# Second attention's value product widened to all 128 partitions, Pool clearing of the probability buffers after the expert layer, and an earlier load and split of the last layer's weights

A Trainium2 kernel in raw Bass, reviewed for correctness before it was run.

## The reference

~~~python
import numpy as np
import jax
import jax.numpy as jnp
def _softmax(x, axis=-1):
    return jax.nn.softmax(x, axis=axis)
def _gelu(x):
    return jax.nn.gelu(x, approximate=True)
def _silu(x):
    return jax.nn.silu(x)
def _sigmoid(x):
    return jax.nn.sigmoid(x)
def _layernorm(x, axis=-1, eps=1e-05):
    m = jnp.mean(x, axis=axis, keepdims=True)
    v = jnp.var(x, axis=axis, keepdims=True)
    return (x - m) / jnp.sqrt(v + eps)
def _scatter_add(tgt, idx, src, axis=0):
    return tgt.at[idx].add(src)
def _segment_sum(src, seg, n):
    return jax.ops.segment_sum(src, seg, n)
kernel_name = 'mk_flamingo_gated_d2_seqx_r4_624281'
def setup_inputs(seed: int=0):
    np.random.seed(seed)
    _w = jnp.asarray
    def _rec_inputs():
        import jax
        import jax.numpy as jnp
        _rk = jax.random.key(seed)
        x = -1.394e-06 + 0.9999 * jax.random.normal(jax.random.fold_in(_rk, 1), (2, 1024, 256), jnp.float32)
        _lenS = 1024 - jax.random.randint(jax.random.fold_in(_rk, 7), (2,), 0, max(1, 1024 // 4) + 1, jnp.int32)
        _lenS2 = 77 - jax.random.randint(jax.random.fold_in(_rk, 8), (2,), 0, max(1, 77 // 4) + 1, jnp.int32)
        _ctx_1024P = jax.random.normal(jax.random.fold_in(_rk, 11), (2, 16, 256), jnp.float32)
        _ctx_1024c = jax.random.dirichlet(jax.random.fold_in(_rk, 511), 0.3 * jnp.ones((16,), jnp.float32), (2, 77))
        _ctx_1024t = jnp.einsum('bsk,bkd->bsd', _ctx_1024c, _ctx_1024P)
        _ctx_1024t = _ctx_1024t * jax.lax.rsqrt(jnp.mean(jnp.square(_ctx_1024t)) + 1e-12) * 0.953939
        ctx_1024 = -0.000292821 + 1.00034 * (_ctx_1024t + 0.3 * jax.random.normal(jax.random.fold_in(_rk, 611), (2, 77, 256), jnp.float32))
        _g = jax.random.normal(jax.random.fold_in(_rk, 9001), (2, 2), jnp.float32)
        _g = jnp.sign(_g) * jnp.maximum(jnp.abs(_g), 1.0) + (_g == 0) * 1.0
        g_xattn = _g[0]
        g_ffn = _g[1]
        return (x, ctx_1024, g_xattn, g_ffn)
    x, ctx_1024, g_xattn, g_ffn = _rec_inputs()
    def _L0_xattn_setup():
        import jax, jax.numpy as jnp
        import numpy as np
        B, N, T = (2, 512, 512)
        ENC, DEC, HID = (256, 256, 256)
        HEADS = 16
        DH = HID // HEADS
        HALF = DH // 2
        LAMBDA_INIT = 0.8
        key = jax.random.key(seed)
        ks = jax.random.split(key, 9)
        s = 0.02
        return {'encoder_feature': jax.random.normal(ks[0], (B, N, ENC), jnp.float32), 'decoder_feature': jax.random.normal(ks[1], (B, T, DEC), jnp.float32), 'Wq': jax.random.normal(ks[2], (HID, DEC), jnp.float32) * s, 'Wk': jax.random.normal(ks[3], (HID, ENC), jnp.float32) * s, 'Wv': jax.random.normal(ks[4], (HID, ENC), jnp.float32) * s, 'lambda_q1': jax.random.normal(ks[5], (HALF,), jnp.float32) * 0.1, 'lambda_q2': jax.random.normal(ks[6], (HALF,), jnp.float32) * 0.1, 'lambda_k1': jax.random.normal(ks[7], (HALF,), jnp.float32) * 0.1, 'lambda_k2': jax.random.normal(ks[8], (HALF,), jnp.float32) * 0.1}
    _L0_xattn_all = _L0_xattn_setup()
    _L0_xattn_in = {k: v for k, v in _L0_xattn_all.items() if k in ('Wq', 'Wk', 'Wv', 'lambda_q1', 'lambda_q2', 'lambda_k1', 'lambda_k2')}
    del _L0_xattn_all
    def _L0_ffn_setup():
        import jax, jax.numpy as jnp
        import numpy as np
        D_MODEL = 256
        D_FF = 1024
        N_ZONES = 8
        TOP_K = 3
        ROUTER_H = 64
        BATCH = 16
        SEQ = 512
        key = jax.random.key(seed)
        ks = jax.random.split(key, 8)
        s = lambda *dims: 1.0 / np.sqrt(dims[-2] if len(dims) > 1 else dims[-1])
        x = jax.random.normal(ks[0], (BATCH, SEQ, D_MODEL), dtype=jnp.float32)
        W1 = jax.random.normal(ks[1], (D_MODEL, ROUTER_H), dtype=jnp.float32) / np.sqrt(D_MODEL)
        b1 = jnp.zeros((ROUTER_H,), dtype=jnp.float32)
        W2 = jax.random.normal(ks[2], (ROUTER_H, N_ZONES), dtype=jnp.float32) / np.sqrt(ROUTER_H)
        b2 = jnp.zeros((N_ZONES,), dtype=jnp.float32)
        Wa = jax.random.normal(ks[3], (N_ZONES, D_MODEL, D_FF), dtype=jnp.float32) / np.sqrt(D_MODEL)
        Wb = jax.random.normal(ks[4], (N_ZONES, D_FF, D_MODEL), dtype=jnp.float32) / np.sqrt(D_FF)
        return {'x': x, 'W1': W1, 'b1': b1, 'W2': W2, 'b2': b2, 'Wa': Wa, 'Wb': Wb}
    _L0_ffn_all = _L0_ffn_setup()
    _L0_ffn_in = {k: v for k, v in _L0_ffn_all.items() if k in ('W1', 'b1', 'W2', 'b2', 'Wa', 'Wb')}
    del _L0_ffn_all
    def _L1_xattn_setup():
        import jax, jax.numpy as jnp
        import numpy as np
        N_HEAD = 16
        D_MODEL = 256
        D_K = D_MODEL // N_HEAD
        def _split_heads(x, B):
            return x.reshape(B, -1, N_HEAD, D_K).transpose(0, 2, 1, 3)
        key = jax.random.key(seed)
        ks = jax.random.split(key, 7)
        B, S = (4, 512)
        scale = 1.0 / np.sqrt(D_MODEL)
        return {'Q': jax.random.normal(ks[0], (B, S, D_MODEL), jnp.float32), 'K': jax.random.normal(ks[1], (B, S, D_MODEL), jnp.float32), 'V': jax.random.normal(ks[2], (B, S, D_MODEL), jnp.float32), 'Wq': jax.random.normal(ks[3], (D_MODEL, D_MODEL), jnp.float32) * scale, 'bq': jnp.zeros((D_MODEL,), jnp.float32), 'Wo': jax.random.normal(ks[4], (D_MODEL, D_MODEL), jnp.float32) * scale, 'bo': jnp.zeros((D_MODEL,), jnp.float32)}
    _L1_xattn_all = _L1_xattn_setup()
    _L1_xattn_in = {k: v for k, v in _L1_xattn_all.items() if k in ('Wq', 'bq', 'Wo', 'bo')}
    del _L1_xattn_all
    def _L1_ffn_setup():
        import jax, jax.numpy as jnp
        import numpy as np
        DIM = 256
        HIDDEN = 768
        SCALE = 1.0 / 127.0
        def _dequant(w_int, dtype):
            return w_int.astype(dtype) * jnp.asarray(SCALE, dtype)
        key = jax.random.key(seed)
        k_x, k_g, k_u, k_d = jax.random.split(key, 4)
        x = jax.random.normal(k_x, (4, 512, DIM), dtype=jnp.float32)
        w_gate = jax.random.randint(k_g, (HIDDEN, DIM), -127, 128, dtype=jnp.int32)
        w_up = jax.random.randint(k_u, (HIDDEN, DIM), -127, 128, dtype=jnp.int32)
        w_down = jax.random.randint(k_d, (DIM, HIDDEN), -127, 128, dtype=jnp.int32)
        return {'x': x, 'w_gate': w_gate, 'w_up': w_up, 'w_down': w_down}
    _L1_ffn_all = _L1_ffn_setup()
    _L1_ffn_in = {k: v for k, v in _L1_ffn_all.items() if k in ('w_gate', 'w_up', 'w_down')}
    del _L1_ffn_all
    return {'x': x, 'ctx_1024': ctx_1024, 'g_xattn': g_xattn, 'g_ffn': g_ffn, 'L0_xattn_Wq': _L0_xattn_in['Wq'], 'L0_xattn_Wk': _L0_xattn_in['Wk'], 'L0_xattn_Wv': _L0_xattn_in['Wv'], 'L0_xattn_lambda_q1': _L0_xattn_in['lambda_q1'], 'L0_xattn_lambda_q2': _L0_xattn_in['lambda_q2'], 'L0_xattn_lambda_k1': _L0_xattn_in['lambda_k1'], 'L0_xattn_lambda_k2': _L0_xattn_in['lambda_k2'], 'L0_ffn_W1': _L0_ffn_in['W1'], 'L0_ffn_b1': _L0_ffn_in['b1'], 'L0_ffn_W2': _L0_ffn_in['W2'], 'L0_ffn_b2': _L0_ffn_in['b2'], 'L0_ffn_Wa': _L0_ffn_in['Wa'], 'L0_ffn_Wb': _L0_ffn_in['Wb'], 'L1_xattn_Wq': _L1_xattn_in['Wq'], 'L1_xattn_bq': _L1_xattn_in['bq'], 'L1_xattn_Wo': _L1_xattn_in['Wo'], 'L1_xattn_bo': _L1_xattn_in['bo'], 'L1_ffn_w_gate': _L1_ffn_in['w_gate'], 'L1_ffn_w_up': _L1_ffn_in['w_up'], 'L1_ffn_w_down': _L1_ffn_in['w_down']}
def reference(x, ctx_1024, g_xattn, g_ffn, L0_xattn_Wq, L0_xattn_Wk, L0_xattn_Wv, L0_xattn_lambda_q1, L0_xattn_lambda_q2, L0_xattn_lambda_k1, L0_xattn_lambda_k2, L0_ffn_W1, L0_ffn_b1, L0_ffn_W2, L0_ffn_b2, L0_ffn_Wa, L0_ffn_Wb, L1_xattn_Wq, L1_xattn_bq, L1_xattn_Wo, L1_xattn_bo, L1_ffn_w_gate, L1_ffn_w_up, L1_ffn_w_down):
    import jax
    import jax.numpy as jnp
    def _L0_xattn_ref(encoder_feature, decoder_feature, Wq, Wk, Wv, lambda_q1, lambda_q2, lambda_k1, lambda_k2):
        import jax, jax.numpy as jnp
        import numpy as np
        B, N, T = (2, 512, 512)
        ENC, DEC, HID = (256, 256, 256)
        HEADS = 16
        DH = HID // HEADS
        HALF = DH // 2
        LAMBDA_INIT = 0.8
        b, n, _ = encoder_feature.shape
        _, t, _ = decoder_feature.shape
        hid = Wq.shape[0]
        dh = hid // HEADS
        half = dh // 2
        q = decoder_feature @ Wq.T
        k = encoder_feature @ Wk.T
        v = encoder_feature @ Wv.T
        q = q.reshape(b, t, 2 * HEADS, half).transpose(0, 2, 1, 3)
        k = k.reshape(b, n, 2 * HEADS, half).transpose(0, 2, 1, 3)
        v = v.reshape(b, n, HEADS, dh).transpose(0, 2, 1, 3)
        lam = jnp.exp(jnp.sum(lambda_q1 * lambda_k1)) - jnp.exp(jnp.sum(lambda_q2 * lambda_k2)) + LAMBDA_INIT
        scale = 1.0 / jnp.sqrt(jnp.float32(half))
        att = jax.nn.softmax(jnp.einsum('bhtd,bhnd->bhtn', q, k) * scale, axis=-1)
        att = att.reshape(b, HEADS, 2, t, n)
        att = att[:, :, 0] - lam * att[:, :, 1]
        out = jnp.einsum('bhtn,bhnd->bhtd', att, v)
        return out.transpose(0, 2, 1, 3).reshape(b, t, hid)
    def _L0_ffn_ref(x, W1, b1, W2, b2, Wa, Wb):
        import jax, jax.numpy as jnp
        import numpy as np
        D_MODEL = 256
        D_FF = 1024
        N_ZONES = 8
        TOP_K = 3
        ROUTER_H = 64
        BATCH = 16
        SEQ = 512
        pooled = x.mean(axis=1)
        h = jnp.tanh(pooled @ W1 + b1)
        logits = h @ W2 + b2
        probs = jax.nn.softmax(logits, axis=-1)
        top_p, top_i = jax.lax.top_k(probs, TOP_K)
        top_w = top_p / top_p.sum(axis=-1, keepdims=True)
        onehot = jax.nn.one_hot(top_i, N_ZONES, dtype=x.dtype)
        w = jnp.einsum('bk,bke->be', top_w, onehot)
        zone_outputs = jnp.zeros_like(x)
        for e in range(N_ZONES):
            z = jax.nn.gelu(x @ Wa[e]) @ Wb[e]
            zone_outputs = zone_outputs + z * w[:, e, None, None]
        return x + zone_outputs
    def _L1_xattn_ref(Q, K, V, Wq, bq, Wo, bo):
        import jax, jax.numpy as jnp
        import numpy as np
        N_HEAD = 16
        D_MODEL = 256
        D_K = D_MODEL // N_HEAD
        def _split_heads(x, B):
            return x.reshape(B, -1, N_HEAD, D_K).transpose(0, 2, 1, 3)
        B = Q.shape[0]
        q = _split_heads(Q @ Wq + bq, B)
        k = _split_heads(K @ Wq + bq, B)
        v = _split_heads(V @ Wq + bq, B)
        scores = jnp.einsum('bhqd,bhkd->bhqk', q, k) / jnp.sqrt(jnp.asarray(D_K, q.dtype))
        attn = jax.nn.softmax(scores, axis=-1)
        out = jnp.einsum('bhqk,bhkd->bhqd', attn, v)
        out = out.transpose(0, 2, 1, 3).reshape(B, -1, D_MODEL)
        return out @ Wo + bo
    def _L1_ffn_ref(x, w_gate, w_up, w_down):
        import jax, jax.numpy as jnp
        import numpy as np
        DIM = 256
        HIDDEN = 768
        SCALE = 1.0 / 127.0
        def _dequant(w_int, dtype):
            return w_int.astype(dtype) * jnp.asarray(SCALE, dtype)
        wg = _dequant(w_gate, x.dtype)
        wu = _dequant(w_up, x.dtype)
        wd = _dequant(w_down, x.dtype)
        gate = jnp.einsum('bsd,hd->bsh', x, wg)
        up = jnp.einsum('bsd,hd->bsh', x, wu)
        h = jax.nn.silu(gate) * up
        return jnp.einsum('bsh,dh->bsd', h, wd)
    x = x + jnp.tanh(g_xattn[0]) * _L0_xattn_ref(ctx_1024, _layernorm(x, axis=-1), L0_xattn_Wq, L0_xattn_Wk, L0_xattn_Wv, L0_xattn_lambda_q1, L0_xattn_lambda_q2, L0_xattn_lambda_k1, L0_xattn_lambda_k2)
    x = x + jnp.tanh(g_ffn[0]) * _L0_ffn_ref(_layernorm(x, axis=-1), L0_ffn_W1, L0_ffn_b1, L0_ffn_W2, L0_ffn_b2, L0_ffn_Wa, L0_ffn_Wb)
    x = x + jnp.tanh(g_xattn[1]) * _L1_xattn_ref(_layernorm(x, axis=-1), ctx_1024, ctx_1024, L1_xattn_Wq, L1_xattn_bq, L1_xattn_Wo, L1_xattn_bo)
    x = x + jnp.tanh(g_ffn[1]) * _L1_ffn_ref(_layernorm(x, axis=-1), L1_ffn_w_gate, L1_ffn_w_up, L1_ffn_w_down)
    return x
_drawn_inputs = setup_inputs
def setup_inputs(seed=0):
    import zlib
    import numpy as np
    out = dict(_drawn_inputs(seed))
    spreads = {'g_ffn': (-1.0, 0.2),
     'L0_ffn_b1': (0.0, 0.1),
     'L0_ffn_b2': (0.0, 0.1),
     'L1_xattn_bq': (0.0, 0.1),
     'L1_xattn_bo': (0.0, 0.1)}
    factors = {'L0_xattn_Wq': 8.0,
     'L0_xattn_Wk': 8.0,
     'L0_xattn_lambda_q1': 8.0,
     'L0_xattn_lambda_q2': 8.0,
     'L0_xattn_lambda_k1': 8.0,
     'L0_xattn_lambda_k2': 6.589}
    for name, (base, spread) in spreads.items():
        noise = np.random.default_rng([zlib.crc32(name.encode()), seed]).standard_normal(out[name].shape)
        drawn = base * np.exp(spread * noise) if base else spread * noise
        out[name] = jnp.asarray(drawn.astype(out[name].dtype))
    for name, factor in factors.items():
        out[name] = (out[name] * factor).astype(out[name].dtype)
    return out
~~~

## The kernel before

This version passed the check below.

Parts that the change does not touch are left out, as marked.

~~~python
from contextlib import ExitStack
import concourse.bass as bass
from concourse import mybir
F32 = mybir.dt.float32
F32R = mybir.dt.float32r
I32 = mybir.dt.int32
U32 = mybir.dt.uint32
ALU = mybir.AluOpType
ACT = mybir.ActivationFunctionType
AX_X = mybir.AxisListType.X
P = 128
B, T, D, S = 2, 1024, 256, 77
NT = 512
J = B * T // NT
TT = NT // P
KC = D // P
G = D // 32
HEADS = (32, 16)
NS = tuple(h // G for h in HEADS)
DV = 16
SCALE = (8 ** -0.5, 16 ** -0.5)
LAMBDA_INIT = 0.8
EPS = 1e-5
NZ, TOPK, RH, FF = 8, 3, 64, 1024
FC = FF // P
Z = B * TOPK
HID = 768
HC = HID // P
DEQ = 1.0 / 127.0
ATT0, FFN0, ATT1, FFN1 = range(4)
SMALL = 13
LAG = 2
ROWS = 96
WIDE = 64
BOTH = (0, 1, 6, 7)
# ... lines 36 to 80 left out
def plan():
    def units(a):
        return 8 if a == 0 else 4
    def maxima(a, j, c):
        half = units(a) // 2
        return [("max", a, j, t, c * half + u) for t in range(TT) for u in range(half)]
    def norm(stage, j):
        return [("stats", stage, j, t) for t in range(TT)] + [("norm", stage, j)]
    def norm_in(side, at, stage, j, gap, turn_gap):
        for i, step in enumerate(norm(stage, j)):
            side.setdefault(at + i // 2, []).append(step)
        side.setdefault(at + 2 + gap, []).append(("scale", stage, j))
        side.setdefault(at + 2 + gap + turn_gap, []).append(("turn", stage, j))
    def keys(a, first, last):
        return [("keys", a, i) for i in range(first, last)]
    def moves(a, j):
        return [("q_move", a, j, c) for c in range(KC)]
    steps = norm(ATT0, 0) + [("weights_split", 1), ("weights_split", 0), ("scale", ATT0, 0), ("turn", ATT0, 0)]
    steps += keys(0, 0, 1) + [("query", 0, 0)] + moves(0, 0) + norm(ATT0, 1) + keys(0, 1, 3) + [("heads", 0, 0)]
    first, second = maxima(0, 0, 0), maxima(0, 0, 1)
    steps += [("scale", ATT0, 1)] + first[:6] + [("turn", ATT0, 1)] + first[6:] + [("coefficients",)] + keys(0, 3, 5)
    steps += [("negmax", 0, 0, 0), ("query", 0, 1), ("q_move", 0, 1, 0)] + second[:10]
    left = []
    for j in range(J):
# ... lines 105 to 108 left out
        if j + 1 < J:
            fillers.append((maxima(0, j + 1, 0), 6, 12))
            side.setdefault(12, []).append(("negmax", 0, j + 1, 0))
            side.setdefault(6 if j else 3, []).append(("q_move", 0, j + 1, 1))
            if j == 0:
                side.setdefault(12, []).append(("heads", 0, 1))
# ... lines 115 to 118 left out
        if j:
            norm_in(side, 4, FFN0, j - 1, 2, 2)
            side.setdefault(9, []).append(("residual", j - 1))
        if j + 2 < J:
            norm_in(side, 8, ATT0, j + 2, 2, 2)
            side.setdefault(15, []).extend([("query", 0, j + 2), ("q_move", 0, j + 2, 0)])
        if j == 2:
            side.setdefault(12, []).append(("route", 0, 0))
            side.setdefault(13, []).extend([("route", 0, 1), ("zone_load", 0)])
            side.setdefault(5, []).append(("wo_split",))
        if j == 3:
# ... lines 130 to 135 left out
    for z in range(Z - 1):
        for f in range(FC):
            side.setdefault(per * z + FC + f + LAG, []).append(("zone_split", z + 1, f))
        if z + 2 < Z:
            side.setdefault(per * z + FC + FC - 1 + LAG, []).extend([("zone_load", z + 2), ("zone_load2", z + 2)])
    for f in range(FC // 2, FC):
        side.setdefault(f - FC // 2, []).append(("zone_split", 0, f))
    side.setdefault(1, []).extend(norm(FFN0, 3))
    side.setdefault(3, []).append(("scale", FFN0, 3))
    side.setdefault(5, []).extend([("turn", FFN0, 3), ("residual", 3)])
    side.setdefault(12, []).append(("route", 1, 0))
    side.setdefault(13, []).append(("route", 1, 1))
    for j in range(3):
        end = per * (TOPK * (j // 2) + TOPK - 1) + FC * (j % 2 + 1) - 1
        side.setdefault(end + LAG, []).append(("evac", FFN0, j))
        side.setdefault(end + LAG + 1, []).append(("out", FFN0, j))
    b1 = per * TOPK
    norm_in(side, b1 + 2, ATT1, 0, 1, 2)
    side.setdefault(b1 + 9, []).extend([("query", 1, 0)] + moves(1, 0))
    norm_in(side, b1 + 8, ATT1, 1, 1, 2)
    side.setdefault(b1 + 16, []).extend([("query", 1, 1)] + moves(1, 1))
    for j in range(2):
        for c in range(KC):
            at = b1 + 14 + 14 * j + 7 * c
            spread(side, maxima(1, j, c), at, at + 6)
            side.setdefault(at + 7, []).append(("negmax", 1, j, c))
    side.setdefault(b1 + 43, []).extend(norm(ATT1, 2))
    side.setdefault(b1 + 45, []).append(("scale", ATT1, 2))
    side.setdefault(b1 + 47, []).append(("turn", ATT1, 2))
    steps += weave([("zone", s) for s in range(per * Z)], side)
    steps += [("zone_end",), ("evac", FFN0, 3), ("query", 1, 2), ("out", FFN0, 3)]
    for j in range(J):
        side, fillers = {}, []
        if j == 0:
            side.setdefault(0, []).extend(norm(ATT1, 3))
            side.setdefault(5, []).extend([("ffn_load", 0), ("ffn_load", 1)])
            side.setdefault(2, []).append(("scale", ATT1, 3))
            side.setdefault(4, []).append(("turn", ATT1, 3))
            side.setdefault(3, []).append(("q_move", 1, 2, 0))
            side.setdefault(7, []).append(("q_move", 1, 2, 1))
        if j == 1:
            side.setdefault(1, []).append(("ffn_split", 0, 0))
            side.setdefault(3, []).append(("ffn_split", 0, 1))
            side.setdefault(4, []).append(("ffn_load", 2))
            side.setdefault(5, []).append(("query", 1, 3))
            side.setdefault(6, []).extend([("q_move", 1, 3, 0), ("ffn_split", 1, 0)])
            side.setdefault(7, []).append(("ffn_split", 1, 1))
            fillers += [(maxima(1, 2, 0), 0, 3), (maxima(1, 2, 1), 4, 7)]
            side.setdefault(4, []).append(("negmax", 1, 2, 0))
            side.setdefault(7, []).append(("negmax", 1, 2, 1))
        if j == 2:
            side.setdefault(0, []).append(("q_move", 1, 3, 1))
            side.setdefault(1, []).append(("ffn_split", 2, 0))
            side.setdefault(3, []).append(("ffn_split", 2, 1))
            fillers += [(maxima(1, 3, 0), 1, 5), (maxima(1, 3, 1), 5, 8)]
            side.setdefault(5, []).append(("negmax", 1, 3, 0))
        if j == 3:
            side.setdefault(0, []).append(("negmax", 1, 3, 1))
        if j:
            side.setdefault(5, []).append(("turn_mix", j - 1))
            side.setdefault(7, []).append(("project", j - 1))
        if j > 1:
            norm_in(side, 0, FFN1, j - 2, 1, 1)
        steps += attention_tile(1, j, side, fillers, left)
    steps += attention_end(left)
    steps += norm(FFN1, 2)
    side = {0: [("scale", FFN1, 2)], 1: [("turn", FFN1, 2)], 3: [("turn_mix", 3)], 5: [("project", 3)],
            6: norm(FFN1, 3), 8: [("scale", FFN1, 3)], 10: [("turn", FFN1, 3)]}
    for j in range(J - 1):
        side.setdefault(HC * (j + 1) - 1 + LAG, []).append(("evac", FFN1, j))
        side.setdefault(HC * (j + 1) + LAG, []).append(("out", FFN1, j))
    steps += weave([("gated", s) for s in range(HC * J)], side)
    steps += [("gated_end",), ("evac", FFN1, 3), ("out", FFN1, 3)]
    return steps
def slots_of(step):
    kind = step[0]
    n = {"turn": KC, "query": KC, "max": 1, "negmax": 1, "route": 1, "out": 2, "turn_mix": KC,
         "project": 2, "keys": 1}.get(kind, 0)
    return [step + (i,) for i in range(n)]
def flamingo(nc, x, ctx_t, g_x, g_f, wq0, wk0, wv0, lq1, lq2, lk1, lk2, w1, b1, w2, b2, wa, wb,
             wq1, bq, bq_c, bq_g, wo, bo, wg, wu, wd, ident_in, pick_in, out):
    PLAN = plan()
    order, aux, seen = {}, {}, {}
    home, uses, turn_now, banks, lent = {}, [0, 0, 0], 0, 3, []
# ... lines 220 to 235 left out
    LENT = [[key for key in lent if key in before], [key for key in lent if key not in before]]
    ctx = ExitStack()
    with ctx:
# ... lines 239 to 248 left out
        X = place("X", [P, J * TT, D], F32)
        XN = place("XN", [P, TT, D], F32)
        XH = place("XH", [P, J, KC, NT], F32R)
        XL = place("XL", [P, J, KC, NT], F32R)
        QH = place("QH", [P, KC, NT], F32R)
        QL = place("QL", [P, KC, NT], F32R)
        QG = [place(f"QG{i}", [P, G, NT], F32R) for i in range(2)]
# ... lines 256 to 259 left out
        KALL = [KA0, KA1]
        KA = [k[:, 0:B * h * S].rearrange("p (b h n) -> p b h n", b=B, h=h) for k, h in zip(KALL, HEADS)]
        KT1 = place("KT1", [P, G, B * S], F32R)
        VALL = [place(f"V{a}", [P, B * D // DV * (DV + 1) + 32 - DV - 1], F32) for a in range(2)]
        V = [v[:, 0:B * D // DV * (DV + 1)].rearrange("p (b h d) -> p b h d", b=B, h=D // DV) for v in VALL]
        p_at = top[0]
        PB = [place(f"PB{i}", [P, 2, NT], F32) for i in range(2)]
        o_at = top[0]
        O = [place(f"O{i}", [P, 8, TT, 32], F32) for i in range(2)]
        MIX = place("MIX", [P, TT, D], F32)
        YS = place("YS", [P, KC, NT], F32)
# ... lines 271 to 275 left out
        NM = place("NM", [P, 2, TT, HEADS[0]], F32)
        NMT = place("NMT", [32 + HEADS[0] // 2, NT], F32R)
        ident = place("ident", [P, P], F32)
        pick = place("pick", [P, sum(NS)], F32)
        BOG = place("BOG", [P, D], F32)
        CF = place("CF", [P, HEADS[0]], F32)
        TG = place("TG", [P, 5], F32)
        GIN = place("GIN", [P, 4], F32)
        LAM2 = place("LAM2", [P, 6], F32)
        BQC = place("BQC", [P, KC], F32)
        BQD = place("BQD", [P, G], F32)
        ST = place("ST", [P, TT, 6], F32)
        MV = place("MV", [P, TT, 2], F32)
        RSTD = place("RSTD", [P, 4, TT], F32)
        AB = place("AB", [P, 2, TT], F32)
        NHALF = place("NHALF", [P, TT], F32)
        RZ = place("RZ", [P, 2, 8, TT], F32)
        POOLED = place("POOLED", [P, KC, J], F32)
        RHID = place("RHID", [RH, 2], F32)
# ... lines 295 to 298 left out
        RT = place("RT", [P, 6, 8], F32)
        RI = place("RI", [P, B, 8], U32)
        WK = place("WK", [P, B, TOPK], F32)
        big = top[0]
        WSA = place("WSA", [P, KC, FF], F32)
        WSB = place("WSB", [P, FC, D], F32)
        split_at = top[0]
        WAH = place("WAH", [P, KC, FF], F32R)
        WAL = place("WAL", [P, KC, FF], F32R)
        WBH = place("WBH", [P, FC, D], F32R)
        WBL = place("WBL", [P, FC, D], F32R)
# ... lines 310 to 313 left out
        WDH = place("WDH", [P, KC, G, 3, 32], F32R)
        WDL = place("WDL", [P, KC, G, 3, 32], F32R)
        WVH = place("WVH", [P, KC, D], F32R)
        WVL = place("WVL", [P, KC, D], F32R)
        CH = place("CH", [P, KC, B * S], F32R)
        CL = place("CL", [P, KC, B * S], F32R)
        CR = place("CR", [P, KC, B * S], F32)
        WOR = place("WOR", [P, KC, D], F32)
        assert top[0] <= pb3_at, top[0]
        top[0] = big
        WKR = place("WKR", [P, KC, D], F32)
        WVR = place("WVR", [P, KC, D], F32)
        WQR = place("WQR", [P, KC, D], F32)
        WQ1R = place("WQ1R", [P, KC, D], F32)
        BQR = place("BQR", [P, D], F32)
        BOR = place("BOR", [P, D], F32)
        LAM = place("LAM", [P, 4, 8], F32)
        pb_at = split_at - 8 * NT
        assert top[0] <= pb_at
        KT = [KT0, KT1]
# ... lines 334 to 336 left out
        WOH = at("WOH", [P, KC, D], F32R, wq_at)
        WOL = at("WOL", [P, KC, D], F32R, wq_at + 2048)
        HH = [at(f"HH{i}", [P, NT], F32R, p_at + 2048 * i) for i in range(2)]
        HL = [at(f"HL{i}", [P, NT], F32R, p_at + 4096 + 2048 * i) for i in range(2)]
        HF = [at(f"HF{i}", [P, NT], F32, ka_at + 4 * (B * HEADS[1] * S + WIDE) + 2048 * i) for i in range(2)]
        SG = [at(f"SG{i}", [P, NT], F32, qg1_at + 2048 * i) for i in range(2)]
        top[0] = big
        WI = [place(f"WI{i}", [P, KC * HID], I32) for i in range(2)]
        WGH = place("WGH", [P, KC, HID], F32R)
        WGL = place("WGL", [P, KC, HID], F32R)
        WUH = place("WUH", [P, KC, HID], F32R)
        WUL = place("WUL", [P, KC, HID], F32R)
        WNH = place("WNH", [P, HC, D], F32R)
        WNL = place("WNL", [P, HC, D], F32R)
        assert top[0] <= 229368, top[0]
        SC = ctx.enter_context(nc.psum_tensor("SC", [P, 2, 2, NT], F32))
        PV = ctx.enter_context(nc.psum_tensor("PV", [P, 2, NT], F32))
        AUX = ctx.enter_context(nc.psum_tensor("AUX", [P, 2, NT], F32))
        def sem(name):
            return ctx.enter_context(nc.semaphore(name))
# ... lines 357 to 390 left out
        def query_moved(eng, n, c):
            eng.wait_ge(q_moved[n % 2][c], 16 * sum(6 if m in BOTH else 12 for m in range(n % 2, n + 1, 2)))
            if n in BOTH:
                eng.wait_ge(pool_moved[n][c], 16 * 6)
# ... lines 395 to 405 left out
        def unit(a, j, u):
            return (J * units[0] if a else 0) + units[a] * j + u
        def probs(n):
            return PB[n % 4] if n % 4 < 2 else PB2[0 if n < A0_UNITS else 1][n % 4 - 2]
        def oct_of(a, j, o):
            return unit(a, j, 0) // 4 + o
        A0_UNITS, ALL_UNITS = unit(1, 0, 0), unit(1, J, 0)
        PER = 2 * FC
        ZSTEPS, GSTEPS = PER * Z, HC * J
        NORMS = [s for s in PLAN if s[0] == "norm"]
        OUTS = [s for s in PLAN if s[0] == "out"]
        EVACS = [s for s in PLAN if s[0] == "evac"]
# ... lines 418 to 421 left out
        def _(sp):
# ... lines 423 to 433 left out
            for step in PLAN:
# ... lines 435 to 467 left out
                elif kind == "zone_load2":
                    z = step[1]
                    if z == 0:
                        sp.wait_ge(pv_done, A0_UNITS // 2)
                    second = wb[bass.ds(e, 1)].rearrange("a (f p) n -> p (a f) n", p=P)
                    sp.dma_start(WSB[:, FC // 2:FC, :], second[:, FC // 2:FC, :]).then_inc(late_in, 16)
                elif kind == "ffn_load":
                    i = step[1]
                    sp.wait_ge(y_done, ZSTEPS)
                    sp.wait_ge(zsplit_done, FC * Z)
                    if i == 2:
# ... lines 479 to 488 left out
        def _(pool):
# ... lines 490 to 502 left out
            pool.memset(NHALF[:, :], -0.5).then_inc(pool_set, 1)
            for v in VALL:
                pool.memset(v[:, :], 0.0).then_inc(pool_set, 1)
            pool.wait_ge(pool_set, 3)
# ... lines 507 to 517 left out
            for step in PLAN:
                kind = step[0]
                if kind == "norm":
                    n = order[step]
                    pool.wait_ge(var_ready, n + 1)
                    pool.tensor_tensor(RSTD[:, 1, :], RSTD[:, 0, :], NHALF[:, :], ALU.pow).then_inc(pool_step, 1)
                    chain += 1
                    pool.wait_ge(pool_step, chain)
                    pool.tensor_tensor(RSTD[:, 3, :], RSTD[:, 2, :], RSTD[:, 1, :], ALU.mult).then_inc(rstd_ready, 1)
                elif kind == "residual":
                    j = step[1]
                    pool.wait_ge(gates_done, 1)
                    pool.wait_ge(xn_ready, order["norm", FFN0, j] + 1)
                    pool.tensor_scalar(AB[:, 0, :], RSTD[:, 1, :], TG[:, 2:3], 1.0, ALU.mult, ALU.add).then_inc(pool_step, 1)
                    pool.tensor_scalar(AB[:, 1, :], RSTD[:, 3, :], TG[:, 2:3], 1.0, ALU.mult, ALU.mult).then_inc(pool_step, 1)
# ... lines 533 to 540 left out
                    ins.then_inc(added, 1)
                elif kind == "q_move" and J * step[1] + step[2] in BOTH:
                    _, a, j, c = step
                    n = J * a + j
                    if n >= 2:
                        pool.wait_ge(sc_ready, unit((n - 2) // J, (n - 2) % J, 0) + units[(n - 2) // J] * (c + 1) // KC)
                    used(pool, ("query", a, j, c))
                    for r in range(2, 4):
                        for q, src in enumerate((QH, QL, QH)):
                            pool.dma_start(QG[n % 2][32 * q:32 * q + 32, 4 * c + r, :].bitcast(F32),
                                           src[32 * r:32 * r + 32, c, :].bitcast(F32)).then_inc(pool_moved[n][c], 16)
                elif kind == "weights_split" and step[1] == 2:
                    pool.wait_ge(split_hi, 5)
                    lo_part(WQ1L[:, :, :], WQ1R[:, :, :], WQ1H[:, :, :]).then_inc(split1_done, 1)
                    pool.wait_ge(split_hi, 6)
                    for c in range(KC):
                        lo_part(WDL[:, c, :, :, :],
                                WQ1R[:, c, :].rearrange("p (g r) -> p g r", r=32).unsqueeze(2).to_broadcast([P, G, 3, 32]),
                                WDH[:, c, :, :, :]).then_inc(split1_done, 1)
                elif kind == "weights_split" and step[1] == 0:
                    for dst, src in small:
                        pool.dma_start(dst, src).then_inc(small_in, 16)
                    pool.wait_ge(rstd_ready, 1)
                    for buffer in PB + PB2[0]:
                        pool.memset(buffer[64:P, :, :], 0.0).then_inc(pb_set, 1)
                    pool.wait_ge(pb_set, 4)
                elif kind == "mix":
                    _, a, j, o = step
                    n = oct_of(a, j, o)
                    part = O[n % 2]
                    rz = RZ[:, n % 2, :, :]
                    xj = X[:, TT * j:TT * (j + 1), :]
                    pool.wait_ge(rz_ready, n + 1)
                    if a == 1:
                        if o == 0:
                            pool.tensor_tensor(xj, xj, BOG[:, :].unsqueeze(1).to_broadcast([P, TT, D]),
                                               ALU.add).then_inc(pool_step, 1)
                            chain += 1
                            if j:
                                filled(pool, ("turn_mix", j - 1, KC - 1))
                        pool.wait_ge(pool_step, chain)
                        pool.tensor_tensor(MIX[:, :, P * o:P * (o + 1)].rearrange("p t (h d) -> p h t d", d=DV),
                                           part[:, :, :, 0:DV], rz.unsqueeze(3).to_broadcast([P, 8, TT, DV]),
                                           ALU.mult).then_inc(mixed, 1)
                        continue
                    pool.tensor_tensor(rz, rz, CF[:, 0:8].unsqueeze(2).to_broadcast([P, 8, TT]), ALU.mult).then_inc(pool_step, 1)
                    chain += 1
                    pool.wait_ge(pool_step, chain)
# ... lines 589 to 599 left out
        def _(act):
# ... lines 601 to 607 left out
            def gated_hi(s):
                act.wait_ge(hf_ready, s + 1)
                if s >= 2:
                    act.wait_ge(gy_done, s - 1)
                act.activation(HH[s % 2][:, :], HF[s % 2][:, :], copy).then_inc(ghh_ready, 1)
            for step in PLAN:
                kind = step[0]
# ... lines 615 to 622 left out
                elif kind == "weights_split":
# ... lines 624 to 626 left out
                    act.activation(WVH[:, :, :], WVR[:, :, :], copy).then_inc(split_hi, 1)
                elif kind == "turn":
                    _, stage, j = step
                    for c in range(KC):
                        filled(act, step + (c,))
                        pooled = {"accum_out": POOLED[:, c, j:j + 1]} if stage == FFN0 else {}
                        act.activation(XH[:, j, c, :], bank(step + (c,)), copy, **pooled).then_inc(hi_ready, 1)
                elif kind == "scale":
                    _, stage, j = step
                    n = order[step]
                    act.wait_ge(rstd_ready, n + 1)
                    if n:
                        filled(act, ("turn",) + NORMS[n - 1][1:] + (KC - 1,))
                    for t in range(TT):
                        ins = act.activation(XN[:, t, :], X[:, TT * j + t, :], ident_f, scale=RSTD[:, 1, t:t + 1],
                                             bias=RSTD[:, 3, t:t + 1])
                    ins.then_inc(xn_ready, 1)
# ... lines 644 to 672 left out
                        act.activation(QH[:, c, :], bank(step + (c,)), ident_f if a else copy, **bias).then_inc(qh_ready, 1)
                elif kind == "negmax":
                    _, a, j, c = step
                    n = J * a + j
                    filled(act, step + (0,))
                    if n:
                        for g in range(G // KC * c, G // KC * (c + 1)):
                            act.wait_ge(m_moved[(n - 1) % 2][g], 16 * ((n - 1) // 2 + 1))
                    n_heads = HEADS[a] // KC
                    act.activation(NMT[32 * c:32 * c + n_heads, :], bank(step + (0,))[0:n_heads, :], copy).then_inc(frees(step + (0,)), 1)
                elif kind == "attend":
                    _, a, j, u = step
                    n = unit(a, j, u)
                    if n == A0_UNITS:
                        filled(act, ("out", FFN0, J - 1, 1))
                    act.wait_ge(sc_ready, n + 1)
                    if n == 0:
                        act.wait_ge(pb_set, 4)
                    if n >= 4:
                        act.wait_ge(pv_done, (n - 4) // 2 + 1)
                    if a == 1 and n < A0_UNITS + 4:
                        act.wait_ge(y_done, ZSTEPS)
                    act.activation(probs(n)[0:S, :, :], SC[0:S, n % 2, :, :], ACT.Exp, scale=SCALE[a]).then_inc(exp_done, 1)
                elif kind == "wo_split":
                    act.wait_ge(wo_in, 32)
                    filled(act, ("query", 0, J - 1, KC - 1))
                    act.activation(WOH[:, :, :], WOR[:, :, :], copy).then_inc(wo_hi, 1)
                elif kind == "route" and step[2] == 0:
                    b = step[1]
                    key = step + (0,)
                    filled(act, key)
                    act.activation(RHID[:, b:b + 1], bank(key)[0:RH, 0:1], ACT.Tanh, bias=B1[:, :],
                                   scale=1.0 / T).then_inc(frees(key), 1)
                elif kind == "route":
                    b = step[1]
                    act.wait_ge(r_max, b + 1)
                    act.activation(RT[:, 3, :], RT[:, 0, :], ACT.Exp, bias=RT[:, 2, 0:1],
                                   accum_out=RT[:, 2, 1:2]).then_inc(r_exp, 1)
                elif kind == "zone_split":
                    _, z, f = step
                    act.wait_ge(zone_in, 32 * (z + 1))
                    if f >= FC // 2:
                        act.wait_ge(late_in, 16 * (z + 1))
                    if z:
                        act.wait_ge(y_done, PER * (z - 1) + FC + f + 1)
                    else:
                        filled(act, ("keys", 1, 4, 0))
# ... lines 720 to 722 left out
                    act.activation(WBH[:, f, :], WSB[:, f, :], copy,
                                   scale=WK[:, z // TOPK, z % TOPK:z % TOPK + 1]).then_inc(zsplit_hi, 1)
                elif kind == "zone":
                    s = step[1]
                    act.wait_ge(h_ready, s + 1)
                    if s >= 2:
                        act.wait_ge(hl_ready, s - 1)
                    else:
                        act.wait_ge(sc_ready, A0_UNITS)
                    act.activation(HF[s % 2][:, :], PV[:, s % 2, :], ACT.Gelu_apprx_tanh)
                    if s >= 2:
                        act.wait_ge(y_done, s - 1)
                    else:
                        act.wait_ge(pv_done, A0_UNITS // 2)
                    act.activation(HH[s % 2][:, :], PV[:, s % 2, :], ACT.Gelu_apprx_tanh).then_inc(act_done, 1)
                elif kind == "zone_end":
                    act.wait_ge(r_done, B)
                    act.activation(RT[:, 3, 0:1], RT[:, 3, 0:1], ACT.Exp)
                elif kind == "evac":
# ... lines 742 to 745 left out
                    if stage == FFN0:
                        act.wait_ge(y_done, zone_end_of(j))
                    for c in range(KC):
                        if stage == FFN1:
                            act.wait_ge(gy_done if c else gy_half, HC * (j + 1) if c else j + 1)
                        if stage == FFN0:
                            ins = act.activation(YS[:, c, :], SC[:, j % 2, c, :], copy)
                        else:
                            ins = act.activation(YS[:, c, :], PV[:, c, :], copy, scale=TG[:, 4:5])
                    ins.then_inc(ys_ready, 1)
                elif kind == "turn_mix":
                    for c in range(KC):
                        filled(act, step + (c,))
                        act.activation(XH[:, step[1], c, :], bank(step + (c,)), copy).then_inc(mix_hi, 1)
                elif kind == "ffn_split":
                    _, i, h = step
                    act.wait_ge(ffn_in[i], 16)
                    dst, src, rows = ffn_half(i, h)
                    act.activation(dst[0][:, rows, :], src, copy).then_inc(fsplit_hi, 1)
                elif kind == "gated":
                    s = step[1]
# ... lines 767 to 769 left out
                    else:
                        act.wait_ge(sc_ready, ALL_UNITS)
                    act.activation(SG[s % 2][:, :], SC[:, s % 2, 0, :], ACT.Silu, scale=DEQ).then_inc(silu_done, 1)
                    if s:
                        gated_hi(s - 1)
# ... lines 775 to 777 left out
        def _(dve):
# ... lines 779 to 816 left out
            for step in PLAN:
# ... lines 818 to 891 left out
                elif kind == "heads":
# ... lines 893 to 898 left out
                    else:
                        dve.wait_ge(sc_ready, A0_UNITS)
                    keys_by_head(a, b)
                elif kind == "query":
# ... lines 903 to 956 left out
                elif kind == "zone_split":
                    _, z, f = step
                    cols = slice(P * f, P * (f + 1))
                    dve.wait_ge(zsplit_hi, 2 * (FC * z + f) + 1)
                    lo_part(WAL[:, :, cols], WSA[:, :, cols], WAH[:, :, cols])
                    dve.wait_ge(zsplit_hi, 2 * (FC * z + f) + 2)
                    if z == 0 and f == FC // 2:
                        dve.wait_ge(pv_done, A0_UNITS // 2)
                    dve.scalar_tensor_tensor(WBL[:, f, :], WSB[:, f, :], WK[:, z // TOPK, z % TOPK:z % TOPK + 1],
                                             WBH[:, f, :].bitcast(F32), ALU.mult, ALU.subtract).then_inc(zsplit_done, 1)
                elif kind == "zone":
                    s = step[1]
                    dve.wait_ge(act_done, s + 1)
                    if s >= 2:
                        dve.wait_ge(y_done, s - 1)
                    else:
                        dve.wait_ge(pv_done, A0_UNITS // 2)
                    lo_part(HL[s % 2][:, :], HF[s % 2][:, :], HH[s % 2][:, :]).then_inc(hl_ready, 1)
                elif kind == "out":
                    _, stage, j = step
# ... lines 977 to 989 left out
                elif kind == "project":
                    j = step[1]
                    for i in range(2):
# ... lines 993 to 995 left out
                        dve.scalar_tensor_tensor(xi, bank(key).rearrange("p (t d) -> p t d", t=2), TG[:, 1:2], xi,
                                                 ALU.mult, ALU.add).then_inc(frees(key), 1)
                elif kind == "ffn_split":
                    _, i, h = step
                    dve.wait_ge(fsplit_hi, 2 * i + h + 1)
                    dst, src, rows = ffn_half(i, h)
                    lo_part(dst[1][:, rows, :], src, dst[0][:, rows, :]).then_inc(fsplit_done, 1)
                elif kind in ("gated", "gated_end"):
                    s = step[1] if kind == "gated" else GSTEPS
# ... lines 1005 to 1012 left out
                    if s:
                        dve.wait_ge(ghh_ready, s)
                        if s >= 3:
                            dve.wait_ge(gy_done, s - 2)
                        lo_part(HL[(s - 1) % 2][:, :], HF[(s - 1) % 2][:, :], HH[(s - 1) % 2][:, :]).then_inc(ghl_ready, 1)
        @block.tensor
        def _(pe):
            def fill(key):
                n, earlier = home[key]
                if earlier:
                    pe.wait_ge(aux_free[n], earlier)
                if key == LENT[0][0]:
                    pe.wait_ge(pv_set, 1)
                if key == LENT[1][0]:
                    pe.wait_ge(act_done, ZSTEPS)
                return bank(key)
            def product(ps, terms, start=True, stop=True):
                passes = [p for lh, ll, rh, rl in terms for p in ((lh, rh), (lh, rl), (ll, rh))]
                for i, (lhs, rhs) in enumerate(passes):
                    ins = pe.matmul(ps, lhs, rhs, start=start and i == 0, stop=stop and i == len(passes) - 1)
                return ins
            def attend_values(a, j, k):
                q = unit(a, j, 0) // 2 + k
                pe.wait_ge(exp_done, 2 * q + 2)
                if q == 0:
                    pe.wait_ge(pv_set, 1)
                if q >= 1:
                    pe.wait_ge(pv_out, q)
                rows = slice(0, P) if a == 0 else slice(0, S)
                for i in range(2):
                    p = probs(2 * q + i)[rows, :, :].rearrange("s i (t q r) -> s i t q r", t=TT, r=32)
                    for n in range(1 if a == 0 else 2):
                        heads = slice(0, 2) if a == 0 else slice(n, n + 1)
                        at_v = (j // 2 * (D // DV) + (2 * k + i if a == 0 else 4 * k + 2 * i + n)) * (DV + 1)
                        v = VALL[a][rows, at_v:at_v + 32]
                        at_h = P * (2 * i + n)
                        for r in range(4):
                            ins = pe.matmul(PV[32 * r:32 * r + 32, 0, at_h:at_h + P * (heads.stop - heads.start)], v,
                                            p[:, heads, :, r, :], start=True, stop=True)
                ins.then_inc(pv_done, 1)
            def zone_out(s):
                z, nt, f = s // PER, s % PER // FC, s % FC
                pe.wait_ge(hl_ready, s + 1)
                first, last = z % TOPK == 0 and f == 0, z % TOPK == TOPK - 1 and f == FC - 1
                if first and z:
                    pe.wait_ge(ys_ready, nt + 1)
                for c in range(KC):
                    cols = slice(P * c, P * (c + 1))
                    ins = product(SC[:, nt, c, :], [(WBH[:, f, cols], WBL[:, f, cols], HH[s % 2][:, :], HL[s % 2][:, :])],
                                  start=first, stop=last)
                ins.then_inc(y_done, 1)
            def gated_out(s):
                j, f = divmod(s, HC)
                pe.wait_ge(ghl_ready, s + 1)
                if f == 0:
                    if j:
# ... lines 1069 to 1073 left out
                for c in range(KC):
                    cols = slice(P * c, P * (c + 1))
                    ins = product(PV[:, c, :], [(WNH[:, f, cols], WNL[:, f, cols], HH[s % 2][:, :], HL[s % 2][:, :])],
                                  start=f == 0, stop=f == HC - 1)
                    if c == 0 and f == HC - 1:
# ... lines 1079 to 1081 left out
            for step in PLAN:
                kind = step[0]
                if kind == "turn":
                    pe.wait_ge(xn_ready, order[step] + 1)
                    for c in range(KC):
# ... lines 1087 to 1090 left out
                elif kind == "keys":
# ... lines 1092 to 1103 left out
                    else:
                        vh, vl = (WVH, WVL) if a == 0 else (WQ1H, WQ1L)
                        cols = slice((i - 3) * S, (i - 2) * S)
                        ins = product(ps[0:S, 0:D], [(CH[:, c, cols], CL[:, c, cols], vh[:, c, :], vl[:, c, :])
                                                     for c in range(KC)])
                    ins.then_inc(aux_ready, 1)
                elif kind == "query":
                    _, a, j = step
                    for c in range(KC):
                        used(pe, ("turn", ATT1 if a else ATT0, j, c))
                    wh, wl = (WQ1H, WQ1L) if a else (WQ0H, WQ0L)
                    if a == 0:
                        pe.wait_ge(split_done, 2)
                    for c in range(KC):
                        cols = slice(P * c, P * (c + 1))
                        product(fill(step + (c,)), [(wh[:, k, cols], wl[:, k, cols], XH[:, j, k, :], XL[:, j, k, :])
                                                    for k in range(KC)]).then_inc(aux_ready, 1)
# ... lines 1121 to 1145 left out
                elif kind == "attend":
# ... lines 1147 to 1150 left out
                    if a == 1 and n < A0_UNITS + 2:
                        pe.wait_ge(ys_ready, 3 + n - A0_UNITS)
                    if n >= 2:
                        pe.wait_ge(exp_done, n - 1)
# ... lines 1155 to 1180 left out
                elif kind == "zone":
# ... lines 1182 to 1191 left out
                    else:
                        pe.wait_ge(pv_out, A0_UNITS // 2)
                        used(pe, LENT[0][-1])
                    cols = slice(P * f, P * (f + 1))
# ... lines 1196 to 1252 left out
def kernel(**inputs):
# ... lines 1254 to 1267 left out
    arrays = {
# ... lines 1269 to 1278 left out
        "bq_c": bq.reshape(KC, P).T, "bq_g": np.tile(bq.reshape(G, 32).T, (3, 1)),
# ... lines 1280 to 1286 left out
    for name, a in arrays.items():
        a = np.ascontiguousarray(a)
        fed[f"in_{name}"] = a
        args.append(nc.dram_tensor(f"in_{name}", a.shape, mybir.dt.from_np(a.dtype), kind="ExternalInput").ap())
    args.append(nc.dram_tensor("out_x", tiles.shape, F32, kind="ExternalOutput").ap())
# ... lines 1292 to 1296 left out
~~~

## The change

The value matmuls of the second attention now contract over all 128 partitions, as those of the first already do, instead of over the 77 context rows. Pool therefore zeroes partitions 64 to 127 of the four probability buffers once the expert layer has released the memory that three of them share with its hidden activations, and ACT waits on `pb_set` in place of `y_done`. The last feed-forward layer's gate and up weights are loaded and split earlier in the plan. Its down split moves to the last tile, and some normalisation and transpose steps shift to balance the engines.

~~~diff
--- before.py
+++ after.py
@@ -167,36 +167,32 @@
     for j in range(J):
         side, fillers = {}, []
         if j == 0:
             side.setdefault(0, []).extend(norm(ATT1, 3))
-            side.setdefault(5, []).extend([("ffn_load", 0), ("ffn_load", 1)])
-            side.setdefault(2, []).append(("scale", ATT1, 3))
-            side.setdefault(4, []).append(("turn", ATT1, 3))
-            side.setdefault(3, []).append(("q_move", 1, 2, 0))
-            side.setdefault(7, []).append(("q_move", 1, 2, 1))
+            side.setdefault(0, []).extend([("ffn_load", 0), ("ffn_load", 1)])
+            side.setdefault(3, []).extend([("scale", ATT1, 3), ("q_move", 1, 2, 0), ("ffn_split", 0, 0)])
+            side.setdefault(5, []).extend([("turn", ATT1, 3), ("ffn_split", 0, 1), ("ffn_load", 2)])
+            side.setdefault(7, []).extend([("q_move", 1, 2, 1), ("ffn_split", 1, 0)])
         if j == 1:
-            side.setdefault(1, []).append(("ffn_split", 0, 0))
-            side.setdefault(3, []).append(("ffn_split", 0, 1))
-            side.setdefault(4, []).append(("ffn_load", 2))
+            side.setdefault(2, []).append(("ffn_split", 1, 1))
             side.setdefault(5, []).append(("query", 1, 3))
-            side.setdefault(6, []).extend([("q_move", 1, 3, 0), ("ffn_split", 1, 0)])
-            side.setdefault(7, []).append(("ffn_split", 1, 1))
+            side.setdefault(6, []).append(("q_move", 1, 3, 0))
             fillers += [(maxima(1, 2, 0), 0, 3), (maxima(1, 2, 1), 4, 7)]
             side.setdefault(4, []).append(("negmax", 1, 2, 0))
             side.setdefault(7, []).append(("negmax", 1, 2, 1))
         if j == 2:
             side.setdefault(0, []).append(("q_move", 1, 3, 1))
-            side.setdefault(1, []).append(("ffn_split", 2, 0))
-            side.setdefault(3, []).append(("ffn_split", 2, 1))
             fillers += [(maxima(1, 3, 0), 1, 5), (maxima(1, 3, 1), 5, 8)]
             side.setdefault(5, []).append(("negmax", 1, 3, 0))
         if j == 3:
             side.setdefault(0, []).append(("negmax", 1, 3, 1))
+            side.setdefault(2, []).append(("ffn_split", 2, 0))
+            side.setdefault(4, []).append(("ffn_split", 2, 1))
         if j:
             side.setdefault(5, []).append(("turn_mix", j - 1))
             side.setdefault(7, []).append(("project", j - 1))
         if j > 1:
-            norm_in(side, 0, FFN1, j - 2, 1, 1)
+            norm_in(side, 0, FFN1, j - 2, 1, 3)
         steps += attention_tile(1, j, side, fillers, left)
     steps += attention_end(left)
     steps += norm(FFN1, 2)
     side = {0: [("scale", FFN1, 2)], 1: [("turn", FFN1, 2)], 3: [("turn_mix", 3)], 5: [("project", 3)],
@@ -563,8 +559,18 @@
                     pool.wait_ge(rstd_ready, 1)
                     for buffer in PB + PB2[0]:
                         pool.memset(buffer[64:P, :, :], 0.0).then_inc(pb_set, 1)
                     pool.wait_ge(pb_set, 4)
+                elif kind == "zone_end":
+                    pool.wait_ge(rstd_ready, sum(NORMS.index(s) < NORMS.index(("norm", ATT1, 3)) for s in NORMS))
+                    pool.wait_ge(hl_ready, ZSTEPS)
+                    pool.memset(PB2[1][1][64:P, :, :], 0.0).then_inc(pb_set, 1)
+                    pool.memset(PB2[1][0][64:P, :, :], 0.0).then_inc(pb_set, 1)
+                    for s in range(2):
+                        pool.wait_ge(y_done, ZSTEPS - 1 + s)
+                        pool.memset(HH[s][64:P, :].bitcast(F32), 0.0).then_inc(pb_set, 1)
+                        pool.memset(HL[s][64:P, :].bitcast(F32), 0.0).then_inc(pb_set, 1)
+                    pool.wait_ge(pb_set, 10)
                 elif kind == "mix":
                     _, a, j, o = step
                     n = oct_of(a, j, o)
                     part = O[n % 2]
@@ -690,9 +696,9 @@
                         act.wait_ge(pb_set, 4)
                     if n >= 4:
                         act.wait_ge(pv_done, (n - 4) // 2 + 1)
                     if a == 1 and n < A0_UNITS + 4:
-                        act.wait_ge(y_done, ZSTEPS)
+                        act.wait_ge(pb_set, (9, 10, 10, 10)[n - A0_UNITS])
                     act.activation(probs(n)[0:S, :, :], SC[0:S, n % 2, :, :], ACT.Exp, scale=SCALE[a]).then_inc(exp_done, 1)
                 elif kind == "wo_split":
                     act.wait_ge(wo_in, 32)
                     filled(act, ("query", 0, J - 1, KC - 1))
@@ -1037,15 +1043,14 @@
                 if q == 0:
                     pe.wait_ge(pv_set, 1)
                 if q >= 1:
                     pe.wait_ge(pv_out, q)
-                rows = slice(0, P) if a == 0 else slice(0, S)
                 for i in range(2):
-                    p = probs(2 * q + i)[rows, :, :].rearrange("s i (t q r) -> s i t q r", t=TT, r=32)
+                    p = probs(2 * q + i)[:, :, :].rearrange("s i (t q r) -> s i t q r", t=TT, r=32)
                     for n in range(1 if a == 0 else 2):
                         heads = slice(0, 2) if a == 0 else slice(n, n + 1)
                         at_v = (j // 2 * (D // DV) + (2 * k + i if a == 0 else 4 * k + 2 * i + n)) * (DV + 1)
-                        v = VALL[a][rows, at_v:at_v + 32]
+                        v = VALL[a][:, at_v:at_v + 32]
                         at_h = P * (2 * i + n)
                         for r in range(4):
                             ins = pe.matmul(PV[32 * r:32 * r + 32, 0, at_h:at_h + P * (heads.stop - heads.start)], v,
                                             p[:, heads, :, r, :], start=True, stop=True)
~~~

## The check

The check is the build for the chip, then a run in the instruction-level simulator with its race detector on. The run must end, and the outputs must be finite and agree with the reference within bounds. The ways it can end:

A. it passes
B. a data race: two accesses to the same memory (SBUF, PSUM or DRAM) that nothing orders, a PSUM bank conflict among them
C. a semaphore race: a wait that different increments can meet, or an increment or clear that is not ordered with a wait and can change what the wait sees
D. deadlock or hang: instructions wait on each other for ever, whether the build finds the cycle, the simulator stops, or the run times out
E. NaN or inf turns up in an output or on the way
F. wrong values: finite, but they differ from the reference by more than the check allows
G. a read of memory that was never written or still holds another tile's data, or an access out of bounds
H. the build refuses the kernel: no space, an operand or instruction that the hardware rules do not allow, or a check of the builder such as low-precision accumulation
I. the chip stops the program with an error

## The review, before the run

**Buffer aliasing after the expert layer.** `HH` sits at `p_at + 2048 * i` and `HL` at `p_at + 4096 + 2048 * i`. So `PB[0]` is exactly HH[0] and HH[1], and `PB[1]` is HL[0] and HL[1]. Clearing partitions 64 to 127 of all four clears every upper byte of both buffers. `exp` writes partitions 0 to 76, so 77 to 127 stay zero for every later unit.

**Release of HH and HL.** ZSTEPS is 16·6 = 96.
- The last even step is 94, and its `zone_out` brings `y_done` to 95. Step 95 brings it to 96.
- `pool.wait_ge(y_done, ZSTEPS - 1 + s)` therefore matches the last PE reader of each slot.
- DVE reads HH and writes HL in `lo_part`, which `pool.wait_ge(hl_ready, ZSTEPS)` covers. ACT's writes reach Pool through `act_done` and then `hl_ready`.

**`pb_set` counts.** There are four early increments, then PB2[1][1]=5, PB2[1][0]=6, HH[0]=7, HL[0]=8, HH[1]=9, HL[1]=10.
- Unit A0_UNITS writes PB[0] and needs 9. The next writes PB[1] and needs 10. The following two need 6 and 5 but wait for 10. The tuple `(9, 10, 10, 10)` is right.
- Only Pool increments the semaphore, in program order, and the early `wait_ge(pb_set, 4)` cannot be confused with later counts.
- Dropping the direct `y_done` wait is safe, since count 9 already follows `y_done` 96.

**PE reads.** `attend_values` waits for `exp_done` 2q+2. ACT has by then waited for the clears of both units in the pair, so the zeros are ordered before the matmul.

**V rows 77 to 127.** `pool.memset(v[:, :], 0.0)` covers all partitions of both VALL tensors, including the 15-column tail. If the ones column extends past row 76, it meets zero probabilities. M=32 with K=128 is the form already used when `a == 0`.

**Deadlock.** Pool blocks at `zone_end` until 96 steps finish.
- Nothing PE, ACT or DVE does up to there needs a later Pool step. Pool's share of `q_move` is only for n in 0, 1, 6, 7.
- The `rstd_ready` wait counts the norms before ("norm", ATT1, 3), which is 11. Pool has issued all of them earlier in the plan.
- ACT's first attend of the second attention then waits for Pool, which depends only on earlier plan steps.

**Weight loads.** `ffn_load` still waits for `y_done` and `zsplit_done`, so moving it to position 0 does not touch live WSA or WAH. Splits keep the order 0,0 to 2,1, matching `2 * i + h + 1`. Load 2 follows split (0, 1) in the same list, and SP issued loads 0 and 1 before its `q_move`. The later split of WNH precedes the first `ghl_ready` in DVE's program order.

**Transposes.** The FFN1 turn moves to position 6. The next scale waits for it through `filled(act, ("turn",) + NORMS[n - 1][1:] ...)`. Bank homes are recomputed from the plan.

**Least trusted place.** The addresses of PB2[1] are not shown. The spare tail of KA0 is 19968 − 10112 = 9856 bytes, which holds two 4096-byte buffers, the first over HF. In that case `hl_ready` 96 also orders the clears, because ACT's first zone steps waited for `sc_ready` A0_UNITS. The danger is an overlap with YS. `filled(act, ("out", FFN0, J - 1, 1))` hints at one, and then `evac` of tile 3 would race with the clear. Clearing PB2[1][1] first suggests that this memory is free early, which does not fit YS.

**Numerics.** Added terms are zero times finite values. The bitcast memset feeds an F32 read.

Chances: A 76%, B 11%, C 3%, D 4%, E 1%, F 2%, G 2%, H 1%, I 0%.

Forecast: A

## The result

The version read memory that it had not written, or went out of bounds.

~~~text
RuntimeError: Attempt to read data for sbuf tensor PB0_62 (id: 19) accessed memory that's potentially conflicting with
  - HH0_126 (line 237, 
~~~

## The repair

A later version passed the same check. Against the failing version:

~~~diff
--- before.py
+++ after.py
@@ -561,20 +561,20 @@
                         pool.memset(buffer[64:P, :, :], 0.0).then_inc(pb_set, 1)
                     pool.wait_ge(pb_set, 4)
                 elif kind == "zone_end":
                     pool.wait_ge(rstd_ready, sum(NORMS.index(s) < NORMS.index(("norm", ATT1, 3)) for s in NORMS))
                     pool.wait_ge(hl_ready, ZSTEPS)
                     pool.memset(PB2[1][1][64:P, :, :], 0.0).then_inc(pb_set, 1)
                     pool.memset(PB2[1][0][64:P, :, :], 0.0).then_inc(pb_set, 1)
                     for s in range(2):
                         pool.wait_ge(y_done, ZSTEPS - 1 + s)
-                        pool.memset(HH[s][64:P, :].bitcast(F32), 0.0).then_inc(pb_set, 1)
-                        pool.memset(HL[s][64:P, :].bitcast(F32), 0.0).then_inc(pb_set, 1)
+                        pool.memset(PB[0][64:P, s, :], 0.0).then_inc(pb_set, 1)
+                        pool.memset(PB[1][64:P, s, :], 0.0).then_inc(pb_set, 1)
                     pool.wait_ge(pb_set, 10)
                 elif kind == "mix":
                     _, a, j, o = step
                     n = oct_of(a, j, o)
                     part = O[n % 2]
                     rz = RZ[:, n % 2, :, :]
                     xj = X[:, TT * j:TT * (j + 1), :]
                     pool.wait_ge(rz_ready, n + 1)
                     if a == 1:
~~~

## Why

**The fault.** Four clears in the new `zone_end` branch of Pool write through the wrong tensor names:

`pool.memset(HH[s][64:P, :].bitcast(F32), 0.0).then_inc(pb_set, 1)`
`pool.memset(HL[s][64:P, :].bitcast(F32), 0.0).then_inc(pb_set, 1)`

The changed value product then reads the same bytes as `PB[0]` and `PB[1]`, through `probs(2 * q + i)[:, :, :]`. The simulator keeps account of which tensor last wrote each byte. It refuses a matmul's read through one name of bytes that still belong to another.

**The addresses.** `o_at` follows the two `PB` buffers, and `p_at = top[0]` stands directly before them. One `PB` holds 2 × 512 × 4 = 4096 bytes per partition. `HH` lies at `p_at + 2048 * i`, so HH[0] is `PB[0][:, 0, :]` and HH[1] is `PB[0][:, 1, :]`. `HL` lies at `p_at + 4096 + 2048 * i` and fills `PB[1]` in the same way.

**The order of events.**
1. The expert layer writes HH and HL on all partitions, so those bytes pass to HH and HL.
2. Pool writes zeros to partitions 64 to 127, still under the names HH and HL. A view made by `bitcast` does not change the tensor.
3. ACT's `exp` writes `probs(n)[0:S, :, :]`, which is partitions 0 to 76 under the name `PB`. Partitions 77 to 127 still belong to HH and HL.
4. The first unit of the second attention is A0_UNITS, which is `J * units[0]`. The definition of `units` is left out, but a unit takes two of a tile's 32 score maps in the first attention, which makes 16 units a tile and A0_UNITS = 4 × 16 = 64. Since 64 % 4 = 0, `probs(64)` is `PB[0]`. Its first matmuls take head slice 0, which is HH[0]'s memory, on all 128 partitions.

That agrees with the message: a read of `PB0_62` conflicts with `HH0_126`. The message does not name the instruction. Among the printed lines, these value matmuls are the only readers of `PB`.

**Why the earlier version passed.** For `a == 1` it used `slice(0, S)`, so PE read only the 77 rows that `exp` had just written as `PB`. The first attention did read all 128 rows. Its zeros were written under the right names by `for buffer in PB + PB2[0]:`.

**The repair.** It replaces the two lines with `PB[0][64:P, s, :]` and `PB[1][64:P, s, :]`. By the arithmetic above these are the same bytes, with the same zeros, in the same order. The increments keep their places: 7, 8, 9 and 10. ACT's `(9, 10, 10, 10)`, the `y_done` waits and the `hl_ready` wait stay as they were.

So the repair corrects whom the bytes belong to and changes nothing in the data. The zeros were already in place and already ordered. In that sense it satisfies the checker and does not mend a computation. Dropping `.bitcast(F32)` only follows from `PB` being F32.

**What is unrelated.** The plan moves, the weight loads and splits, the two `PB2[1]` clears, the widening of `v` and the ACT wait all remain in the passing version.

**Not settled.** The message is cut off after its first entry, so it does not show whether HH1 was listed too. HL would be expected to raise the same complaint when `PB[1]` is read; this was not run on its own.

## On a chip

Probably only the checker objects. The clears put zeros in the same bytes, under the same semaphores, as the repaired version, and by the Trainium skill's page "SBUF — State Buffer" an operand is a start address with steps and counts, so a tensor's name does not reach the engine. This rests on that page and the code; no chip run is shown.

## The review in hindsight

The review found the exact overlap and then stopped one step short: "Clearing partitions 64 to 127 of all four clears every upper byte of both buffers." It assumed that zeros written as HH and HL may be read as `PB`. Checking bytes, counts and order was not enough, because the simulator also asks which tensor a byte belongs to.

Three places in the code pointed there before any run. The first attention's zeros are written with `for buffer in PB + PB2[0]:`. The new branch clears `PB2[1]` under its own name but the other two buffers as `HH[s]` and `HL[s]`. And `exp` takes back only `[0:S]`, which leaves partitions 77 to 127 with HH and HL when the product now reads all 128.

The remark "The bitcast memset feeds an F32 read" touched the very pair of accesses and looked only at the dtype. The least trust went to the address of `PB2[1]`, and G received 2%. The findings on `pb_set`, on the release of the buffers and on the plan's order agree with the repair, which left those counts, waits and plan lines alone.

## What to carry to other kernels

When two tensors share addresses, check for each read which name last wrote every byte it covers, partition by partition, and not only that the value and the order are right. A change that widens a matmul's read past the rows its producer writes needs the padding written, and for this simulator written through the name that is read. A `bitcast` view still belongs to its original tensor.
